# Selective-scan inner loop: two-deep decay and state buffers, regrouped vector work, and a reordered tensor-engine schedule

A Trainium2 kernel in raw Bass, reviewed for correctness before it was run.

## The reference

~~~python
import numpy as np
import jax
import jax.numpy as jnp
def _softmax(x, axis=-1):
    return jax.nn.softmax(x, axis=axis)
def _gelu(x):
    return jax.nn.gelu(x, approximate=True)
def _silu(x):
    return jax.nn.silu(x)
def _sigmoid(x):
    return jax.nn.sigmoid(x)
def _layernorm(x, axis=-1, eps=1e-05):
    m = jnp.mean(x, axis=axis, keepdims=True)
    v = jnp.var(x, axis=axis, keepdims=True)
    return (x - m) / jnp.sqrt(v + eps)
def _scatter_add(tgt, idx, src, axis=0):
    return tgt.at[idx].add(src)
def _segment_sum(src, seg, n):
    return jax.ops.segment_sum(src, seg, n)
kernel_name = 'mk_macaron_d2_jaxref_r8_ca16bf'
def setup_inputs(seed: int=0):
    np.random.seed(seed)
    _w = jnp.asarray
    def _L0_attn_setup():
        import jax, jax.numpy as jnp
        import numpy as np
        B, S, D_IN = (2, 256, 128)
        D_OUT, H, WINDOW = (128, 16, 64)
        HD = D_OUT // H
        key = jax.random.key(seed)
        k1, k2, k3, k4 = jax.random.split(key, 4)
        scale_in = 1.0 / np.sqrt(D_IN)
        scale_out = 1.0 / np.sqrt(D_OUT)
        return {'x': jax.random.normal(k1, (B, S, D_IN), dtype=jnp.float32), 'w_qkv': jax.random.normal(k2, (3 * D_OUT, D_IN), dtype=jnp.float32) * scale_in, 'w_out': jax.random.normal(k3, (D_OUT, D_OUT), dtype=jnp.float32) * scale_out, 'b_out': jax.random.normal(k4, (D_OUT,), dtype=jnp.float32) * scale_out}
    _L0_attn_in = _L0_attn_setup()
    def _L0_ffn_setup():
        import jax, jax.numpy as jnp
        import numpy as np
        B, T, D = (1, 256, 128)
        E, DFF = (8, 512)
        def _gating(logits):
            S, num_e = logits.shape
            gates = jax.nn.softmax(logits.astype(jnp.float32), axis=1)
            idx1 = jnp.argmax(gates, axis=1)
            mask1 = jax.nn.one_hot(idx1, num_e, dtype=jnp.int32)
            logits_ex1 = jnp.where(mask1.astype(bool), -jnp.inf, logits)
            idx2 = jnp.argmax(logits_ex1, axis=1)
            mask2 = jax.nn.one_hot(idx2, num_e, dtype=jnp.int32)
            loc1 = jnp.cumsum(mask1, axis=0) - 1
            loc2 = jnp.cumsum(mask2, axis=0) - 1 + jnp.sum(mask1, axis=0, keepdims=True)
            loc1_s = jnp.sum(loc1 * mask1, axis=1)
            loc2_s = jnp.sum(loc2 * mask2, axis=1)
            g1 = jnp.sum(gates * mask1, axis=1)
            g2 = jnp.sum(gates * mask2, axis=1)
            denom = jnp.maximum(g1 + g2, jnp.finfo(jnp.float32).eps)
            g1, g2 = (g1 / denom, g2 / denom)
            cap = S
            loc1_sc = jax.nn.one_hot(loc1_s, cap, dtype=jnp.float32)
            loc2_sc = jax.nn.one_hot(loc2_s, cap, dtype=jnp.float32)
            combine = (g1[:, None] * mask1)[:, :, None] * loc1_sc[:, None, :] + (g2[:, None] * mask2)[:, :, None] * loc2_sc[:, None, :]
            dispatch_mask = combine != 0
            return (combine.astype(logits.dtype), dispatch_mask)
        key = jax.random.key(seed)
        k1, k2, k3, k4 = jax.random.split(key, 4)
        x = jax.random.normal(k1, (B, T, D), dtype=jnp.float32)
        Wg = jax.random.normal(k2, (D, E), dtype=jnp.float32) * (1.0 / np.sqrt(D))
        w1 = jax.random.normal(k3, (D, DFF), dtype=jnp.float32) * (1.0 / np.sqrt(D))
        w2 = jax.random.normal(k4, (DFF, D), dtype=jnp.float32) * (1.0 / np.sqrt(DFF))
        return {'x': x, 'Wg': Wg, 'w1': w1, 'w2': w2}
    _L0_ffn_in = _L0_ffn_setup()
    def _L1_attn_setup():
        import jax, jax.numpy as jnp
        import numpy as np
        from jax import lax
        D_MODEL = 128
        D_STATE = 16
        D_CONV = 4
        EXPAND = 2
        D_INNER = EXPAND * D_MODEL
        DT_RANK = -(-D_MODEL // 16)
        B, L = (2, 128)
        def _selective_scan(u, delta, a, b, c):
            deltaA = jnp.exp(jnp.einsum('bld,dn->bldn', delta, a))
            deltaBu = jnp.einsum('bld,bln,bld->bldn', delta, b, u)
            def step(h, inp):
                dA_t, dBu_t, c_t = inp
                h = dA_t * h + dBu_t
                y = jnp.einsum('bdn,bn->bd', h, c_t)
                return (h, y)
            h0 = jnp.zeros((u.shape[0], u.shape[2], a.shape[1]), dtype=u.dtype)
            xs = (jnp.moveaxis(deltaA, 1, 0), jnp.moveaxis(deltaBu, 1, 0), jnp.moveaxis(c, 1, 0))
            _, ys = lax.scan(step, h0, xs)
            return jnp.moveaxis(ys, 0, 1)
        key = jax.random.key(seed)
        ks = jax.random.split(key, 10)
        s = 0.02
        x = jax.random.normal(ks[0], (B, L, D_MODEL), dtype=jnp.float32)
        in_proj_w = jax.random.normal(ks[1], (2 * D_INNER, D_MODEL), dtype=jnp.float32) * s
        in_proj_b = jnp.zeros((2 * D_INNER,), dtype=jnp.float32)
        conv_w = jax.random.normal(ks[2], (D_INNER, 1, D_CONV), dtype=jnp.float32) * 0.1
        conv_b = jnp.zeros((D_INNER,), dtype=jnp.float32)
        x_proj_w = jax.random.normal(ks[3], (DT_RANK + 2 * D_STATE, D_INNER), dtype=jnp.float32) * s
        dt_proj_w = jax.random.normal(ks[4], (D_INNER, DT_RANK), dtype=jnp.float32) * s
        dt_proj_b = jnp.zeros((D_INNER,), dtype=jnp.float32)
        A_log = jnp.log(jnp.broadcast_to(jnp.arange(1, D_STATE + 1, dtype=jnp.float32), (D_INNER, D_STATE)))
        D_param = jnp.ones((D_INNER,), dtype=jnp.float32)
        out_proj_w = jax.random.normal(ks[5], (D_MODEL, D_INNER), dtype=jnp.float32) * s
        out_proj_b = jnp.zeros((D_MODEL,), dtype=jnp.float32)
        return dict(x=x, in_proj_w=in_proj_w, in_proj_b=in_proj_b, conv_w=conv_w, conv_b=conv_b, x_proj_w=x_proj_w, dt_proj_w=dt_proj_w, dt_proj_b=dt_proj_b, A_log=A_log, D_param=D_param, out_proj_w=out_proj_w, out_proj_b=out_proj_b)
    _L1_attn_in = _L1_attn_setup()
    def _L1_ffn_setup():
        import jax, jax.numpy as jnp
        import numpy as np
        EPS = 1e-08
        def _ternary_linear(x, w):
            alpha = jnp.mean(jnp.abs(w))
            w_t = jnp.sign(w) * (jnp.abs(w) > 0.5 * alpha).astype(w.dtype)
            w_q = w + jax.lax.stop_gradient(w_t - w)
            d = x.shape[-1]
            rms = jnp.sqrt(jnp.sum(x * x, axis=-1, keepdims=True)) / jnp.sqrt(jnp.asarray(d, x.dtype))
            x_norm = x / (rms + EPS)
            return jnp.einsum('bsd,fd->bsf', x_norm, w_q)
        key = jax.random.key(seed)
        k1, k2, k3 = jax.random.split(key, 3)
        d_model, d_ff = (128, 512)
        B, S = (4, 512)
        x = jax.random.normal(k1, (B, S, d_model), dtype=jnp.float32)
        w_up = jax.random.normal(k2, (d_ff, d_model), dtype=jnp.float32) * 0.02
        w_down = jax.random.normal(k3, (d_model, d_ff), dtype=jnp.float32) * 0.02
        return {'x': x, 'w_up': w_up, 'w_down': w_down}
    _L1_ffn_in = _L1_ffn_setup()
    _d = {'L0_attn_x': _L0_attn_in['x'], 'L0_attn_w_qkv': _L0_attn_in['w_qkv'], 'L0_attn_w_out': _L0_attn_in['w_out'], 'L0_attn_b_out': _L0_attn_in['b_out'], 'L0_ffn_Wg': _L0_ffn_in['Wg'], 'L0_ffn_w1': _L0_ffn_in['w1'], 'L0_ffn_w2': _L0_ffn_in['w2'], 'L1_attn_in_proj_w': _L1_attn_in['in_proj_w'], 'L1_attn_in_proj_b': _L1_attn_in['in_proj_b'], 'L1_attn_conv_w': _L1_attn_in['conv_w'], 'L1_attn_conv_b': _L1_attn_in['conv_b'], 'L1_attn_x_proj_w': _L1_attn_in['x_proj_w'], 'L1_attn_dt_proj_w': _L1_attn_in['dt_proj_w'], 'L1_attn_dt_proj_b': _L1_attn_in['dt_proj_b'], 'L1_attn_A_log': _L1_attn_in['A_log'], 'L1_attn_D_param': _L1_attn_in['D_param'], 'L1_attn_out_proj_w': _L1_attn_in['out_proj_w'], 'L1_attn_out_proj_b': _L1_attn_in['out_proj_b'], 'L1_ffn_w_up': _L1_ffn_in['w_up'], 'L1_ffn_w_down': _L1_ffn_in['w_down']}
    _x0 = _d['L0_attn_x']
    _d['L0_attn_x'] = jax.random.normal(jax.random.fold_in(jax.random.key(seed), 1), (2, 1024, 128), dtype=_x0.dtype)
    del _x0
    return _d
def reference(L0_attn_x, L0_attn_w_qkv, L0_attn_w_out, L0_attn_b_out, L0_ffn_Wg, L0_ffn_w1, L0_ffn_w2, L1_attn_in_proj_w, L1_attn_in_proj_b, L1_attn_conv_w, L1_attn_conv_b, L1_attn_x_proj_w, L1_attn_dt_proj_w, L1_attn_dt_proj_b, L1_attn_A_log, L1_attn_D_param, L1_attn_out_proj_w, L1_attn_out_proj_b, L1_ffn_w_up, L1_ffn_w_down):
    def _L0_attn_ref(x, w_qkv, w_out, b_out):
        import jax, jax.numpy as jnp
        import numpy as np
        B, S, D_IN = (2, 256, 128)
        D_OUT, H, WINDOW = (128, 16, 64)
        HD = D_OUT // H
        b, s, _ = x.shape
        qkv = jnp.einsum('bsi,oi->bso', x, w_qkv)
        q, k, v = jnp.split(qkv, 3, axis=-1)
        def heads(t):
            return t.reshape(b, s, H, HD).transpose(0, 2, 1, 3)
        q, k, v = (heads(q), heads(k), heads(v))
        scores = jnp.einsum('bhqd,bhkd->bhqk', q, k) / jnp.sqrt(jnp.asarray(HD, x.dtype))
        i = jnp.arange(s)[:, None]
        j = jnp.arange(s)[None, :]
        allowed = (j <= i) & (i - j < WINDOW)
        scores = jnp.where(allowed[None, None], scores, jnp.asarray(-jnp.inf, x.dtype))
        attn = jax.nn.softmax(scores, axis=-1)
        ctx = jnp.einsum('bhqk,bhkd->bhqd', attn, v)
        ctx = ctx.transpose(0, 2, 1, 3).reshape(b, s, D_OUT)
        return jnp.einsum('bso,po->bsp', ctx, w_out) + b_out
    def _L0_ffn_ref(x, Wg, w1, w2):
        import jax, jax.numpy as jnp
        import numpy as np
        B, T, D = (1, 256, 128)
        E, DFF = (8, 512)
        def _gating(logits):
            S, num_e = logits.shape
            gates = jax.nn.softmax(logits.astype(jnp.float32), axis=1)
            idx1 = jnp.argmax(gates, axis=1)
            mask1 = jax.nn.one_hot(idx1, num_e, dtype=jnp.int32)
            logits_ex1 = jnp.where(mask1.astype(bool), -jnp.inf, logits)
            idx2 = jnp.argmax(logits_ex1, axis=1)
            mask2 = jax.nn.one_hot(idx2, num_e, dtype=jnp.int32)
            loc1 = jnp.cumsum(mask1, axis=0) - 1
            loc2 = jnp.cumsum(mask2, axis=0) - 1 + jnp.sum(mask1, axis=0, keepdims=True)
            loc1_s = jnp.sum(loc1 * mask1, axis=1)
            loc2_s = jnp.sum(loc2 * mask2, axis=1)
            g1 = jnp.sum(gates * mask1, axis=1)
            g2 = jnp.sum(gates * mask2, axis=1)
            denom = jnp.maximum(g1 + g2, jnp.finfo(jnp.float32).eps)
            g1, g2 = (g1 / denom, g2 / denom)
            cap = S
            loc1_sc = jax.nn.one_hot(loc1_s, cap, dtype=jnp.float32)
            loc2_sc = jax.nn.one_hot(loc2_s, cap, dtype=jnp.float32)
            combine = (g1[:, None] * mask1)[:, :, None] * loc1_sc[:, None, :] + (g2[:, None] * mask2)[:, :, None] * loc2_sc[:, None, :]
            dispatch_mask = combine != 0
            return (combine.astype(logits.dtype), dispatch_mask)
        d_model = x.shape[2]
        xs = x.reshape(-1, d_model)
        logits = xs @ Wg
        combine, dispatch_mask = _gating(logits)
        dispatched = jnp.einsum('sec,sm->ecm', dispatch_mask.astype(jnp.float32), xs)
        expert_out = jax.nn.relu(dispatched @ w1) @ w2
        out = jnp.einsum('sec,ecm->sm', combine, expert_out)
        return out.reshape(x.shape)
    def _L1_attn_ref(x, in_proj_w, in_proj_b, conv_w, conv_b, x_proj_w, dt_proj_w, dt_proj_b, A_log, D_param, out_proj_w, out_proj_b):
        import jax, jax.numpy as jnp
        import numpy as np
        from jax import lax
        D_MODEL = 128
        D_STATE = 16
        D_CONV = 4
        EXPAND = 2
        D_INNER = EXPAND * D_MODEL
        DT_RANK = -(-D_MODEL // 16)
        B, L = (2, 128)
        def _selective_scan(u, delta, a, b, c):
            deltaA = jnp.exp(jnp.einsum('bld,dn->bldn', delta, a))
            deltaBu = jnp.einsum('bld,bln,bld->bldn', delta, b, u)
            def step(h, inp):
                dA_t, dBu_t, c_t = inp
                h = dA_t * h + dBu_t
                y = jnp.einsum('bdn,bn->bd', h, c_t)
                return (h, y)
            h0 = jnp.zeros((u.shape[0], u.shape[2], a.shape[1]), dtype=u.dtype)
            xs = (jnp.moveaxis(deltaA, 1, 0), jnp.moveaxis(deltaBu, 1, 0), jnp.moveaxis(c, 1, 0))
            _, ys = lax.scan(step, h0, xs)
            return jnp.moveaxis(ys, 0, 1)
        x_and_res = x @ in_proj_w.T + in_proj_b
        x_b, res = jnp.split(x_and_res, [D_INNER], axis=-1)
        xc = jnp.transpose(x_b, (0, 2, 1))
        xc = lax.conv_general_dilated(xc, conv_w, window_strides=(1,), padding=[(D_CONV - 1, 0)], dimension_numbers=('NCH', 'OIH', 'NCH'), feature_group_count=D_INNER)
        xc = xc + conv_b[None, :, None]
        x_b = jax.nn.silu(jnp.transpose(xc, (0, 2, 1)))
        x_dbl = x_b @ x_proj_w.T
        delta, b, c = jnp.split(x_dbl, [DT_RANK, DT_RANK + D_STATE], axis=-1)
        delta = jax.nn.softplus(delta @ dt_proj_w.T + dt_proj_b)
        a = -jnp.exp(A_log)
        y = _selective_scan(x_b, delta, a, b, c)
        y = y + x_b * D_param
        y = y * jax.nn.silu(res)
        return y @ out_proj_w.T + out_proj_b
    def _L1_ffn_ref(x, w_up, w_down):
        import jax, jax.numpy as jnp
        import numpy as np
        EPS = 1e-08
        def _ternary_linear(x, w):
            alpha = jnp.mean(jnp.abs(w))
            w_t = jnp.sign(w) * (jnp.abs(w) > 0.5 * alpha).astype(w.dtype)
            w_q = w + jax.lax.stop_gradient(w_t - w)
            d = x.shape[-1]
            rms = jnp.sqrt(jnp.sum(x * x, axis=-1, keepdims=True)) / jnp.sqrt(jnp.asarray(d, x.dtype))
            x_norm = x / (rms + EPS)
            return jnp.einsum('bsd,fd->bsf', x_norm, w_q)
        h = jax.nn.gelu(_ternary_linear(x, w_up), approximate=False)
        return _ternary_linear(h, w_down)
    x = L0_attn_x
    x = x + 0.5 * _L0_ffn_ref(_layernorm(x, axis=-1), L0_ffn_Wg, L0_ffn_w1, L0_ffn_w2)
    x = x + _L0_attn_ref(_layernorm(x, axis=-1), L0_attn_w_qkv, L0_attn_w_out, L0_attn_b_out)
    x = x + 0.5 * _L0_ffn_ref(_layernorm(x, axis=-1), L0_ffn_Wg, L0_ffn_w1, L0_ffn_w2)
    x = x + 0.5 * _L1_ffn_ref(_layernorm(x, axis=-1), L1_ffn_w_up, L1_ffn_w_down)
    x = x + _L1_attn_ref(_layernorm(x, axis=-1), L1_attn_in_proj_w, L1_attn_in_proj_b, L1_attn_conv_w, L1_attn_conv_b, L1_attn_x_proj_w, L1_attn_dt_proj_w, L1_attn_dt_proj_b, L1_attn_A_log, L1_attn_D_param, L1_attn_out_proj_w, L1_attn_out_proj_b)
    x = x + 0.5 * _L1_ffn_ref(_layernorm(x, axis=-1), L1_ffn_w_up, L1_ffn_w_down)
    return x
_drawn_inputs = setup_inputs
def setup_inputs(seed=0):
    import zlib
    import numpy as np
    out = dict(_drawn_inputs(seed))
    spreads = {'L1_attn_in_proj_b': (0.0, 0.8),
     'L1_attn_conv_b': (0.0, 0.8),
     'L1_attn_dt_proj_b': (0.0, 0.8),
     'L1_attn_D_param': (1.0, 0.6),
     'L1_attn_out_proj_b': (0.0, 0.8)}
    factors = {'L0_ffn_Wg': 8.0,
     'L1_attn_in_proj_w': 8.0,
     'L1_attn_conv_w': 8.0,
     'L1_attn_x_proj_w': 8.0,
     'L1_attn_dt_proj_w': 8.0,
     'L1_attn_A_log': 8.0,
     'L1_attn_out_proj_w': 8.0}
    for name, (base, spread) in spreads.items():
        noise = np.random.default_rng([zlib.crc32(name.encode()), seed]).standard_normal(out[name].shape)
        drawn = base * np.exp(spread * noise) if base else spread * noise
        out[name] = jnp.asarray(drawn.astype(out[name].dtype))
    for name, factor in factors.items():
        out[name] = (out[name] * factor).astype(out[name].dtype)
    return out
~~~

## The kernel before

This version passed the check below.

Parts that the change does not touch are left out, as marked.

~~~python
from contextlib import ExitStack
import concourse.bass as bass
from concourse import mybir
F32 = mybir.dt.float32
BF16 = mybir.dt.bfloat16
ALU = mybir.AluOpType
ACT = mybir.ActivationFunctionType
AX = mybir.AxisListType
P = 128
CH = 512
TPC = CH // P
LN_EPS = 1e-5
RMS_EPS = 1e-8
F32_EPS = 1.1920928955078125e-07
MASKED = -1.0e30
FREE = 2
def macaron_kernel(nc, x_in, w_qkvT, w_outT, b_out, Wg, w1, w2, in_wT, in_b, conv_w, conv_b,
                   xp_wT, dt_wT, dt_b, A_log, D_param, op_wT, op_b, upT, downT, out):
    B, L, D = x_in.shape
    T = B * L
    NT = T // P
    NC = T // CH
    TPB = L // P
    E = Wg.shape[1]
    DFF = w1.shape[1]
    KB = DFF // P
    H, HD, WIN = 16, 8, 64
    JG = 4
    HPG = H // JG
    DI = in_wT.shape[1] // 2
    HV = DI // P
    DC = conv_w.shape[1]
    NS = A_log.shape[1]
    RK = dt_wT.shape[0]
    KS3 = 3 * 2 * NS
    x_src = x_in.rearrange("b (t p) d -> p (b t) d", p=P)
    x_dst = out.rearrange("b (t p) d -> p (b t) d", p=P)
    with ExitStack() as ctx:
        def sb(name, shape, dt=F32):
            return ctx.enter_context(nc.sbuf_tensor(name, shape, dt))
        def sem(name):
            return ctx.enter_context(nc.semaphore(name))
# ... lines 43 to 57 left out
        bdt = sb("bdt", [P, HV])
        alog = sb("alog", [P, HV * NS])
        aneg = sb("aneg", [P, HV * NS])
        dpar = sb("dpar", [P, HV])
        wop = sb("wop", [P, HV, P])
        bop = sb("bop", [1, P])
        ident = sb("ident", [P, P])
        identb = sb("identb", [P, P], BF16)
        ones = sb("ones", [P, P])
        mask = sb("mask", [P, NT, P], BF16)
        qmask = sb("qmask", [P, HPG])
        sel = sb("sel", [KS3, 2 * NS, P], BF16)
        diagD = sb("diagD", [P, HV, P])
        half = sb("half", [P, H])
# ... lines 72 to 82 left out
        xn = sb("xn", [P, CH])
        xT = sb("xT", [P, CH])
        hT = sb("hT", [P, KB, CH])
        hsq = sb("hsq", [P, KB, CH])
        top = sb("top", [P, TPC, 8])
        topd = sb("topd", [P, TPC, 8])
        tope = sb("tope", [P, TPC, 8])
        gz = sb("gz", [P, 8, TPC])
        g12 = sb("g12", [P, TPC, 2])
        gn = sb("gn", [P, TPC, 2])
        gs = sb("gs", [P, TPC])
        aw = sb("aw", [P, DFF])
        asum = sb("asum", [P, 2])
        thr = sb("thr", [P, 4])
        xw = sb("xw", [P, P // 2 + P])
        qm = sb("qm", [P, HPG, P])
        kT = sb("kT", [P, P // 2 + P])
        va = sb("va", [P, 2, H, HD + 1])
        ssub = sb("ssub", [P, JG, HPG * P])
        pT = sb("pT", [P, 2, HPG * P])
        smax = sb("smax", [P, H])
        rden = sb("rden", [P, H])
        cx = sb("cx", [P, H, HD])
        cxT = sb("cxT", [P, P])
        xb = sb("xb", [P, 2, HV, DC - 1 + CH])
        cacc = sb("cacc", [P, HV, CH])
        u = sb("u", [P, HV, T])
        g = sb("g", [P, HV, T])
        s3 = sb("s3", [KS3, L], BF16)
        hi3 = sb("hi3", [KS3, L], BF16)
        r3 = sb("r3", [KS3, L])
        xd = sb("xd", [P, L])
        delta = sb("delta", [P, HV, L])
        ea = sb("ea", [P, HV, L])
        eb = sb("eb", [P, HV, L])
        du = sb("du", [P, HV, L])
        dA = sb("dA", [P, HV, L])
        dBu = sb("dBu", [P, HV, L])
        hst = sb("hst", [P, HV, L])
        hC = sb("hC", [P, HV, L])
        Cs = sb("Cs", [P, 2, L])
        bank = [ctx.enter_context(nc.psum_tensor(f"bank{i}", [P, 512], F32)) for i in range(4)]
        bk45 = ctx.enter_context(nc.psum_tensor("bk45", [P, 1024], F32))
        bk67 = ctx.enter_context(nc.psum_tensor("bk67", [P, 1024], F32))
        psT, psD = bk45[:, 0:512], bk45[:, 512:1024]
        psG, psQ = bk67[:, 0:512], bk67[:, 512:1024]
        w_in = sem("w_in")
        x_inp = sem("x_inp")
        w_moe = sem("w_moe")
        set_pool = sem("set_pool")
        set_attn = sem("set_attn")
        set_ssm = sem("set_ssm")
        set_pool_step = sem("set_pool_step")
        set_pe = sem("set_pe")
        set_act = sem("set_act")
        set_dve = sem("set_dve")
        set_dve_step = sem("set_dve_step")
        out_done = sem("out_done")
        def layer_norm_semaphores(name, ternary=False):
            return {
                "stats": sem(name + "_stats"),
                "ln_step": sem(name + "_lnstep"),
                "nscale": sem(name + "_nscale") if ternary else None,
                "veps": sem(name + "_veps"),
                "rstd": sem(name + "_rstd"),
                "xn": sem(name + "_xn"),
                "xpose": sem(name + "_xpose"),
            }
        class Ffn:
            def __init__(self, name, ternary, w_up, w_down, func):
                self.ternary, self.w_up, self.w_down, self.func = ternary, w_up, w_down, func
                self.ln = layer_norm_semaphores(name, ternary)
                self.xn, self.xpose = self.ln["xn"], self.ln["xpose"]
                self.xT = sem(name + "_xT")
                self.up = sem(name + "_up")
# ... lines 158 to 166 left out
                else:
# ... lines 168 to 170 left out
                    self.scale = sem(name + "_scale")
        moe0 = Ffn("moe0", False, w1s, w2s, ACT.Relu)
        moe1 = Ffn("moe1", False, w1s, w2s, ACT.Relu)
        ter0 = Ffn("ter0", True, wup, wdn, ACT.Gelu)
        ter1 = Ffn("ter1", True, wup, wdn, ACT.Gelu)
        at = {k: sem("at_" + k) for k in (
            "xw", "xsh", "qkv", "qk", "v", "s", "max", "sub",
# ... lines 178 to 180 left out
        m2 = {k: sem("m2_" + k) for k in (
            "xp", "s3step", "r3", "xd", "dt", "ea", "eb", "ln", "poolstep", "corr", "dstep", "delta",
            "B", "C", "Cs", "mul", "yg", "op", "xupd")}
        dA_done = [sem(f"dA_done{h}") for h in range(HV)]
        scanned = [sem(f"scanned{h}") for h in range(HV)]
        hC_done = [sem(f"hC_done{h}") for h in range(HV)]
        reduced = [sem(f"reduced{h}") for h in range(HV)]
        def xs(tok0, n):
            return x[:, bass.ds(tok0, n)]
# ... lines 190 to 193 left out
        def carry_wait_pool():
            nc.gpsimd.tensor_tensor(carrier[:, 0:1], half[:, 0:1], half[:, 0:1], ALU.mult)
        def stepper(eng, s, base):
            count = [0]
# ... lines 198 to 202 left out
        LN_DVE = {False: 1, True: 4}
# ... lines 204 to 212 left out
        def ln_apply(dve, r, idx, tok0, nt, ternary):
            dve.wait_ge(r["rstd"], idx + 1)
            scale = powers[:, 0:nt]
            if ternary:
                link = stepper(dve, r["ln_step"], idx * LN_DVE[ternary] + 1)
                link(nc.vector.tensor_tensor(rr[:, 0:nt], powers[:, TPC:TPC + nt], powers[:, 0:nt], ALU.mult))
                carry_wait_vector()
                nc.vector.tensor_scalar(rr[:, 0:nt], rr[:, 0:nt], RMS_EPS, None, ALU.add).then_inc(r["ln_step"], 1)
# ... lines 221 to 223 left out
                scale = nscale[:, 0:nt]
                nc.vector.tensor_tensor(scale, powers[:, 0:nt], sd[:, 0:nt], ALU.mult).then_inc(r["nscale"], 1)
                dve.wait_ge(r["nscale"], idx + 1)
            if not isinstance(idx, int) or idx > 0:
# ... lines 228 to 232 left out
        def ln_pool(pool, r, idx, nt, ternary):
# ... lines 234 to 240 left out
            pool.wait_ge(r["veps"], idx + 1)
            nc.gpsimd.tensor_tensor(powers[:, 0:n], veps[:, 0:n], lnpow[:, 0:n], ALU.pow).then_inc(r["rstd"], 1)
        def ffn_vector(dve, f, before, count):
            dve.wait_ge(before, count)
# ... lines 245 to 266 left out
            def rms(c):
                link = stepper(dve, f.gstep, c * 2)
                dve.wait_ge(f.ssq, c + 1 + FREE)
                nc.vector.tensor_scalar(gz[:, 0, :], psG[:, 0:TPC], 1.0 / DFF, None, ALU.mult).then_inc(f.gsum, 1)
                dve.wait_ge(f.rms, c + 1)
                link(nc.vector.tensor_scalar(gz[:, 2, :], gz[:, 1, :], RMS_EPS, 2.0, ALU.add, ALU.mult))
# ... lines 273 to 297 left out
        def ffn_pool(pool, f):
            def squares(c):
                for k in range(KB):
                    pool.wait_ge(f.h, c * KB + k + 1)
                    if not isinstance(c, int) or c > 0:
                        pool.wait_ge(f.ssq, c + FREE)
                    nc.gpsimd.tensor_tensor(hsq[:, k, :], hT[:, k, :], hT[:, k, :], ALU.mult).then_inc(f.hsq, 1)
            def root(c):
                pool.wait_ge(f.gsum, c + 1)
                nc.gpsimd.tensor_tensor(gz[:, 1, :], gz[:, 0, :], half[:, 0:TPC], ALU.pow).then_inc(f.rms, 1)
            ln_pool(pool, f.ln, 0, TPC, f.ternary)
            ln_pool(pool, f.ln, 1, TPC, f.ternary)
# ... lines 310 to 326 left out
        def ffn_tensor(pe, f):
            def up(c):
                pe.wait_ge(f.xT, c + 1)
                if not f.ternary:
                    if not isinstance(c, int) or c > 0:
                        pe.wait_ge(f.topd, c + FREE)
                    for i in range(TPC):
                        last = nc.tensor.matmul(psG[:, i * 8:(i + 1) * 8], xT[:, i * P:(i + 1) * P], wg[:, :],
                                                start=True, stop=True)
                    last.then_inc(f.logit, 1)
                for k in range(KB):
                    nc.tensor.matmul(bank[k][:, :], f.w_up[:, k * P:(k + 1) * P], xT[:, :],
                                     start=True, stop=True).then_inc(f.up, 1)
            def down(c):
                if not isinstance(c, int) or c > 0:
                    pe.wait_ge(f.xupd, c + FREE)
                for k in range(KB):
                    pe.wait_ge(f.h, c * KB + k + 1)
# ... lines 345 to 369 left out
        def ffn_scalar(act, f):
            def hidden(c):
                for k in range(KB):
                    act.wait_ge(f.up, c * KB + k + 1)
                    nc.scalar.activation(hT[:, k, :], bank[k][:, :], f.func).then_inc(f.h, 1)
            def gate(c):
                act.wait_ge(f.topd, c + 1 + FREE)
                nc.scalar.activation(tope[:, :, :], topd[:, :, :], ACT.Exp).then_inc(f.tope, 1)
            if f.ternary:
                nc.scalar.preload_act_table(f.func)
# ... lines 380 to 393 left out
        def attn_vector(dve):
            dve.wait_ge(moe0.xupd, NC + FREE)
            psO = psD[:, 0:H * (HD + 1)].rearrange("p (h e) -> p h e", e=HD + 1)
            psP = psD[:, 160:160 + P]
# ... lines 398 to 400 left out
            def context(t):
# ... lines 402 to 404 left out
                nc.vector.tensor_tensor(cx[:, :, :], psO[:, :, 0:HD],
                                        rden[:, :].rearrange("p (h o) -> p h o", o=1).to_broadcast([P, H, HD]),
                                        ALU.mult).then_inc(at["cx"], 1)
            def soften(t, j):
                s3d = bank[j][:, :].rearrange("p (a k) -> p a k", a=HPG)
# ... lines 410 to 437 left out
        def attn_tensor(pe):
# ... lines 439 to 442 left out
            def xpose(t):
                pe.wait_ge(at["xn"], t + 1)
                if not isinstance(t, int) or t > 1:
                    pe.wait_ge(at["xupd"], t - 1)
                nc.tensor.transpose(psX, xn[:, 0:P], ident[:, :]).then_inc(at["xpose"], 1)
            def qkv(t):
                pe.wait_ge(at["xw"], t + 1)
# ... lines 450 to 521 left out
            def ctx_t(t):
                pe.wait_ge(at["cx"], t + 1)
                nc.tensor.transpose(psX, cx[:, :, :].rearrange("p h e -> p (h e)"), ident[:, :]).then_inc(at["cxt"], 1)
            def project(t):
                pe.wait_ge(at["cxs"], t + 1)
                nc.tensor.matmul(psP, cxT[:, :], wo[:, :], start=True, stop=False)
                nc.tensor.matmul(psP, ones[0:1, :], bo[0:1, :], start=False, stop=True).then_inc(at["op"], 1)
            xpose(0)
            qkv(0)
# ... lines 531 to 533 left out
        def attn_scalar(act):
# ... lines 535 to 559 left out
            def probs(t, j):
                act.wait_ge(at["sub"], t * JG + j + 1)
                nc.scalar.activation(ssub[:, j, :], ssub[:, j, :], ACT.Exp).then_inc(at["p"], 1)
            def probs_t(t, j):
                act.wait_ge(at["pt"], t * JG + j + 1)
# ... lines 565 to 591 left out
        CPB = L // CH
        PROJ = 2 * HV
        def ssm1_vector(dve):
            dve.wait_ge(ter0.xupd, NC + FREE)
            def ln(c):
                ln_stats(dve, m1, c, c * CH, TPC, False)
                ln_apply(dve, m1, c, c * CH, TPC, False)
            def conv(c, r):
                link = stepper(dve, m1["cstep"], c * (DC - 1))
                dve.wait_ge(m1["xb"], (c + 1) * HV + FREE)
                if not isinstance(c, int) or c > 0:
                    dve.wait_ge(m1["u"], c + FREE)
                for k in range(DC):
                    for h in range(HV):
                        src = xb[:, r, h, k:k + CH]
                        if k == 0:
                            last = nc.vector.tensor_scalar(cacc[:, h, :], src, cw[:, h, k:k + 1], cb[:, h:h + 1],
                                                           ALU.mult, ALU.add)
                        else:
                            last = nc.vector.scalar_tensor_tensor(out=cacc[:, h, :], in0=src, scalar=cw[:, h, k:k + 1],
                                                                  in1=cacc[:, h, :], op0=ALU.mult, op1=ALU.add)
                    if k < DC - 1:
                        link(last)
                last.then_inc(m1["conv"], 1)
            ln(0)
            with dve.Fori(0, B - 1) as b:
                for r in range(CPB):
                    ln(b * CPB + r + 1)
                    conv(b * CPB + r, r)
            c0 = (B - 1) * CPB
            for r in range(CPB):
                if r < CPB - 1:
                    ln(c0 + r + 1)
                conv(c0 + r, r)
        def ssm1_pool(pool):
            with pool.Fori(0, NC) as c:
                ln_pool(pool, m1, c, TPC, False)
        def ssm1_tensor(pe):
            def proj(c):
                pe.wait_ge(m1["xT"], c + 1)
                if not isinstance(c, int) or c > 0:
                    pe.wait_ge(m1["xb"], c * HV + FREE)
                    pe.wait_ge(m1["g"], c + FREE)
                for k in range(PROJ):
                    nc.tensor.matmul(bank[k][:, :], win[:, k * P:(k + 1) * P], xT[:, :],
                                     start=True, stop=True).then_inc(m1["proj"], 1)
            transposes(pe, m1["xn"], m1["xpose"], m1["xT"], 0)
            with pe.Fori(0, NC - 1) as c:
                proj(c)
                transposes(pe, m1["xn"], m1["xpose"], m1["xT"], c + 1)
            proj(NC - 1)
        def ssm1_scalar(act):
            def chunk(c, r, last):
                if r > 0:
                    act.wait_ge(m1["xb"], c * HV + FREE)
                    for h in range(HV):
                        i = nc.scalar.copy(xb[:, r, h, 0:DC - 1], xb[:, r - 1, h, CH:CH + DC - 1])
                for h in range(HV):
                    act.wait_ge(m1["proj"], c * PROJ + h + 1)
                    nc.scalar.activation(xb[:, r, h, DC - 1:], bank[h][:, :], ACT.Identity,
                                         bias=bin_[:, h:h + 1]).then_inc(m1["xb"], 1)
                act.wait_ge(m1["proj"], (c + 1) * PROJ)
                for h in range(HV):
                    i = nc.scalar.activation(g[:, h, bass.ds(c * CH, CH)], bank[HV + h][:, :], ACT.Silu,
                                             bias=bin_[:, HV + h:HV + h + 1])
                i.then_inc(m1["g"], 1)
# ... lines 658 to 664 left out
            copy_xT(act, m1["xpose"], m1["xT"], m1["proj"], 0, 0)
            with act.Fori(0, B - 1) as b:
                for r in range(CPB):
                    chunk(b * CPB + r, r, False)
            for r in range(CPB):
                chunk((B - 1) * CPB + r, r, r == CPB - 1)
        def ssm2_vector(dve):
            with dve.Fori(0, B) as b:
                link = stepper(dve, m2["s3step"], b * 3)
                dve.wait_ge(m2["xd"], b + 1)
                link(nc.vector.tensor_tensor(r3[:, :], bk45[0:KS3, :], hi3[:, :], ALU.subtract))
                nc.vector.tensor_copy(s3[2 * NS:4 * NS, :], r3[2 * NS:4 * NS, :])
                link(nc.vector.tensor_copy(hi3[4 * NS:KS3, :], r3[4 * NS:KS3, :]))
                link(nc.vector.tensor_tensor(s3[4 * NS:KS3, :], r3[4 * NS:KS3, :], hi3[4 * NS:KS3, :], ALU.subtract))
                nc.vector.tensor_copy(s3[0:2 * NS, :], hi3[0:2 * NS, :]).then_inc(m2["r3"], 1)
                link = stepper(dve, m2["dstep"], b * 3)
                dve.wait_ge(m2["ea"], b + 1)
                for h in range(HV):
                    for r in range(CPB):
                        last = nc.vector.tensor_scalar(delta[:, h, r * CH:(r + 1) * CH], bank[h * CPB + r][:, :],
                                                       bdt[:, h:h + 1], 0.0, ALU.add, ALU.max)
                link(last)
                dve.wait_ge(m2["ln"], b + 1)
                link(nc.vector.tensor_tensor(delta[:, :, :], delta[:, :, :], du[:, :, :], ALU.add))
                dve.wait_ge(m2["corr"], b + 1)
                link(nc.vector.tensor_tensor(delta[:, :, :], delta[:, :, :], eb[:, :, :], ALU.add))
                nc.vector.tensor_tensor(du[:, :, :], delta[:, :, :], u[:, :, bass.ds(b * L, L)],
                                        ALU.mult).then_inc(m2["delta"], 1)
                dve.wait_ge(m2["delta"], b + 1)
                carry_wait_vector()
                with dve.Fori(0, NS // 2) as pair:
                    for q in range(2):
                        k = b * NS + pair * 2 + q
                        dve.wait_ge(m2["B"], k + 1)
                        for h in range(HV):
                            nc.vector.tensor_tensor(dBu[:, h, :], bk45[:, :], du[:, h, :], ALU.mult
                                                    ).then_inc(m2["mul"], 1)
                            dve.wait_ge(m2["mul"], k * HV + h + 1 + FREE)
                            dve.wait_ge(dA_done[h], k + 1)
                            dve.wait_ge(hC_done[h], k + FREE)
                            nc.vector.tensor_tensor_scan(hst[:, h, :], dA[:, h, :], dBu[:, h, :], 0.0,
                                                         ALU.mult, ALU.add).then_inc(scanned[h], 1)
                for h in range(HV):
                    dve.wait_ge(reduced[h], (b + 1) * NS + FREE)
                    for r in range(CPB):
                        last = nc.vector.tensor_tensor(hC[:, h, r * CH:(r + 1) * CH], bank[h * CPB + r][:, :],
                                                       g[:, h, bass.ds(b * L + r * CH, CH)], ALU.mult)
                last.then_inc(m2["yg"], 1)
                dve.wait_ge(m2["op"], b + 1)
                nc.vector.tensor_tensor(xs(b * L, L), bk45[:, :], xs(b * L, L), ALU.add).then_inc(m2["xupd"], 1)
        def ssm2_pool(pool):
            with pool.Fori(0, B) as b:
                link = stepper(pool, m2["poolstep"], b)
                pool.wait_ge(m2["eb"], b + 1)
                carry_wait_pool()
                link(nc.gpsimd.tensor_scalar(ea[:, :, :], eb[:, :, :], 1.0, -1.0, ALU.add, ALU.add))
                pool.wait_ge(m2["ln"], b + 1)
                nc.gpsimd.tensor_tensor(eb[:, :, :], eb[:, :, :], ea[:, :, :], ALU.subtract).then_inc(m2["corr"], 1)
                with pool.Fori(0, NS // 2) as pair:
                    for q in range(2):
                        k = b * NS + pair * 2 + q
                        pool.wait_ge(m2["Cs"], k + 1 + FREE)
                        for h in range(HV):
                            pool.wait_ge(scanned[h], k + 1 + FREE)
                            pool.wait_ge(reduced[h], k + FREE)
                            nc.gpsimd.tensor_tensor(hC[:, h, :], hst[:, h, :], Cs[:, q, :], ALU.mult
                                                    ).then_inc(hC_done[h], 1)
        def ssm2_tensor(pe):
            pe.wait_ge(m1["u"], NC + FREE)
            with pe.Fori(0, B) as b:
                pe.wait_ge(m2["xupd"], b + FREE)
                for r in range(CPB):
                    for h in range(HV):
                        last = nc.tensor.matmul(bk45[0:KS3 + RK, r * CH:(r + 1) * CH], wx[:, h, :],
                                                u[:, h, bass.ds(b * L + r * CH, CH)], start=(h == 0), stop=(h == HV - 1))
                last.then_inc(m2["xp"], 1)
                pe.wait_ge(m2["xd"], b + 1)
                for h in range(HV):
                    for r in range(CPB):
                        last = nc.tensor.matmul(bank[h * CPB + r][:, :], wdt[KS3:KS3 + RK, h * P:(h + 1) * P],
                                                xd[KS3:KS3 + RK, r * CH:(r + 1) * CH], start=True, stop=True)
                last.then_inc(m2["dt"], 1)
                pe.wait_ge(m2["r3"], b + 1)
                pe.wait_ge(m2["delta"], b + 1)
                for h in range(HV):
                    for r in range(CPB):
                        nc.tensor.matmul(bank[h * CPB + r][:, :], diagD[:, h, :], u[:, h, bass.ds(b * L + r * CH, CH)],
                                         start=True, stop=False, skip_group_check=True)
                def spread(n):
                    k = b * NS + n
                    pe.wait_ge(m2["mul"], k * HV + FREE)
                    for r in range(CPB):
                        last = nc.tensor.matmul(bk45[:, r * CH:(r + 1) * CH], sel[:, n, :], s3[:, r * CH:(r + 1) * CH],
                                                start=True, stop=True)
                    last.then_inc(m2["B"], 1)
                    pe.wait_ge(m2["Cs"], k + FREE)
                    for r in range(CPB):
                        last = nc.tensor.matmul(bk67[:, r * CH:(r + 1) * CH], sel[:, n + NS, :],
                                                s3[:, r * CH:(r + 1) * CH], start=True, stop=True)
                    last.then_inc(m2["C"], 1)
                def reduce(n):
                    k = b * NS + n
                    for h in range(HV):
                        pe.wait_ge(hC_done[h], k + 1 + FREE)
                        for r in range(CPB):
                            last = nc.tensor.matmul(bank[h * CPB + r][:, :], ident[:, :], hC[:, h, r * CH:(r + 1) * CH],
                                                    start=False, stop=True, skip_group_check=True)
                        last.then_inc(reduced[h], 1)
                spread(0)
                with pe.Fori(0, NS // 2 - 1) as pair:
                    for q in range(2):
                        spread(pair * 2 + q + 1)
                        reduce(pair * 2 + q)
                spread(NS - 1)
                reduce(NS - 2)
                reduce(NS - 1)
                pe.wait_ge(m2["yg"], b + 1)
                for t in range(TPB):
                    o = bk45[:, t * P:(t + 1) * P]
                    nc.tensor.matmul(o, ones[0:1, :], bop[0:1, :], start=True, stop=False)
                    for h in range(HV):
                        last = nc.tensor.matmul(o, hC[:, h, t * P:(t + 1) * P], wop[:, h, :],
                                                start=False, stop=(h == HV - 1))
                last.then_inc(m2["op"], 1)
        def ssm2_scalar(act):
            nc.scalar.preload_act_table_set("natural_log_exp_and_others")
            with act.Fori(0, B) as b:
                act.wait_ge(m2["xp"], b + 1)
                nc.scalar.copy(hi3[:, :], bk45[0:KS3, :])
                nc.scalar.copy(xd[KS3:KS3 + RK, :], bk45[KS3:KS3 + RK, :]).then_inc(m2["xd"], 1)
                act.wait_ge(m2["dt"], b + 1)
                for h in range(HV):
                    for r in range(CPB):
                        last = nc.scalar.activation(ea[:, h, r * CH:(r + 1) * CH], bank[h * CPB + r][:, :], ACT.Abs,
                                                    bias=bdt[:, h:h + 1])
                last.then_inc(m2["ea"], 1)
                act.wait_ge(m2["ea"], b + 1)
                nc.scalar.activation(eb[:, :, :], ea[:, :, :], ACT.Exp, scale=-1.0).then_inc(m2["eb"], 1)
                act.wait_ge(m2["eb"], b + 1)
                nc.scalar.activation(du[:, :, :], eb[:, :, :], ACT.Ln, bias=1.0).then_inc(m2["ln"], 1)
                act.wait_ge(m2["delta"], b + 1)
                with act.Fori(0, NS // 2) as pair:
                    for q in range(2):
                        n = pair * 2 + q
                        k = b * NS + n
                        def decay(h):
                            act.wait_ge(scanned[h], k + FREE)
                            nc.scalar.activation(dA[:, h, :], delta[:, h, :], ACT.Exp,
                                                 scale=aneg[:, bass.ds(n + h * NS, 1)]).then_inc(dA_done[h], 1)
                        decay(0)
                        act.wait_ge(m2["C"], k + 1)
                        for h in range(HV):
                            act.wait_ge(hC_done[h], k - 1 + FREE)
                        nc.scalar.copy(Cs[:, q, :], bk67[:, :]).then_inc(m2["Cs"], 1)
                        for h in range(1, HV):
                            decay(h)
        def weights_vector(dve):
            dve.wait_ge(w_in, 16 * len(loads))
            link = stepper(dve, set_dve_step, 0)
            nc.vector.tensor_reduce(asum[:, 0:1], wup[:, :], AX.X, ALU.add, apply_absolute_value=True)
            link(nc.vector.tensor_reduce(asum[:, 1:2], wdn[:, :, :], AX.XY, ALU.add, apply_absolute_value=True))
            dve.wait_ge(set_act, 1)
            nc.vector.tensor_scalar(aneg[:, :], aneg[:, :], -1.0, None, ALU.mult)
            for h in range(HV):
                nc.vector.tensor_scalar(diagD[:, h, :], ident[:, :], dpar[:, h:h + 1], None, ALU.mult)
            dve.wait_ge(set_pe, 1)
            nc.vector.tensor_scalar(thr[:, 0:2], psG[:, 0:2], 0.5 / (DFF * D), None, ALU.mult)
            link(nc.vector.tensor_scalar(thr[:, 2:4], psG[:, 0:2], -0.5 / (DFF * D), None, ALU.mult))
            for i, w in enumerate((wup[:, :], wdn[:, :, :].rearrange("p k n -> p (k n)"))):
                link(nc.vector.tensor_scalar(aw[:, :], w, thr[:, i:i + 1], None, ALU.is_gt))
                link(nc.vector.scalar_tensor_tensor(out=w, in0=w, scalar=thr[:, 2 + i:3 + i], in1=aw[:, :],
                                                    op0=ALU.is_lt, op1=ALU.subtract))
                last = nc.vector.tensor_scalar(w, w, -1.0, None, ALU.mult)
            last.then_inc(set_dve, 1)
        credited = [m1["xb"], m1["u"], m1["g"], m2["xupd"], m2["mul"], m2["Cs"]] + scanned + hC_done + reduced
        for f in (moe0, moe1, ter0, ter1):
            credited += [f.xupd, f.ssq if f.ternary else f.topd]
        first_loads = [
            (wg[:, :], Wg), (w1s[:, :], w1), (w2s[:, :, :], w2.rearrange("(k p) n -> p k n", p=P)),
        ]
        loads = [
            (wqkv[:, :], w_qkvT), (wo[:, :], w_outT), (bo[:, :], b_out.rearrange("(o n) -> o n", o=1)),
            (wup[:, :], upT), (wdn[:, :, :], downT.rearrange("(k p) n -> p k n", p=P)),
            (win[:, :], in_wT), (bin_[:, :], in_b),
            (cw[:, :, :], conv_w.rearrange("(h p) k -> p h k", p=P)), (cb[:, :], conv_b),
            (wdt[KS3:KS3 + RK, :], dt_wT), (bdt[:, :], dt_b),
            (alog[:, :].rearrange("p (h n) -> p h n", h=HV), A_log.rearrange("(h p) n -> p h n", p=P)),
            (dpar[:, :], D_param),
            (wop[:, :, :], op_wT.rearrange("(h p) n -> p h n", p=P)), (bop[:, :], op_b.rearrange("(o n) -> o n", o=1)),
        ]
        xpv = xp_wT.rearrange("(h p) n -> p h n", p=P)
        for r in range(3):
            loads.append((wx[:, :, r * 2 * NS:(r + 1) * 2 * NS], xpv[:, :, RK:RK + 2 * NS]))
        loads.append((wx[:, :, KS3:KS3 + RK], xpv[:, :, 0:RK]))
        block = ctx.enter_context(nc.Block())
        @block.sync
        def _(sp):
# ... lines 862 to 866 left out
            for s in credited:
                sp.sem_inc(s, FREE)
            for c in range(NC):
                sp.wait_ge(ter1.xupd, c + 1 + FREE)
                sp.dma_start(x_dst[:, c * TPC:(c + 1) * TPC, :],
                             x[:, c * CH:(c + 1) * CH].rearrange("p (t d) -> p t d", d=D)).then_inc(out_done, 16)
            sp.wait_ge(out_done, 16 * NC)
        @block.gpsimd
        def _(pool):
            link = stepper(pool, set_pool_step, 0)
            def select(t, op, fill, base, pattern, mult):
                link(nc.gpsimd.affine_select(out=t, in_=t, compare_op=op, fill=fill, base=base, pattern=pattern,
                                             channel_multiplier=mult))
            link(nc.gpsimd.memset(lnpow[:, 0:TPC], -0.5))
            link(nc.gpsimd.memset(lnpow[:, TPC:], 0.5))
            link(nc.gpsimd.memset(half[:, :], 0.5))
            link(nc.gpsimd.memset(lneps[:, :], LN_EPS))
            link(nc.gpsimd.memset(zeros[:, :], 0.0))
            link(nc.gpsimd.memset(ident[:, :], 0.0))
            select(ident[:, :], ALU.not_equal, 1.0, 0, [[-1, P]], 1)
            nc.gpsimd.memset(ones[:, :], 1.0).then_inc(set_pool, 1)
            ffn_pool(pool, moe0)
            link(nc.gpsimd.memset(identb[:, :], 0.0))
            select(identb[:, :], ALU.not_equal, 1.0, 0, [[-1, P]], 1)
            link(nc.gpsimd.memset(qmask[:, :], HD ** -0.5))
            for j in range(JG):
                select(qmask[32 * j:32 * j + 32, :], ALU.is_ge, 0.0, 0, [[-HD, HPG]], 1)
            for j in range(JG):
                select(qmask[32 * j:32 * j + 32, :], ALU.is_ge, 0.0, HD - 1, [[HD, HPG]], -1)
            link(nc.gpsimd.memset(mask[:, :, :], 0.0))
            for s in range(2):
                select(mask[64 * s:64 * s + 64, :, :], ALU.is_gt, MASKED, 0, [[0, NT], [1, P]], -1)
            for s in range(2):
                select(mask[64 * s:64 * s + 64, :, :], ALU.is_ge, MASKED, 64, [[0, NT], [-1, P]], 1)
            for b in range(B):
                link(nc.gpsimd.memset(mask[0:64, b * TPB, 0:64], MASKED))
            link(nc.gpsimd.memset(xw[:, :], 0.0))
            link(nc.gpsimd.memset(kT[:, :], 0.0))
            nc.gpsimd.memset(va[:, :, :, :], 1.0).then_inc(set_attn, 1)
            attn_pool(pool)
            link(nc.gpsimd.memset(xb[:, :, :, :], 0.0))
            link(nc.gpsimd.memset(sel[:, :, :], 0.0))
            for r in range(2):
                select(sel[:, :, :], ALU.not_equal, 1.0, -2 * NS * r, [[-1, 2 * NS], [0, P]], 1)
            nc.gpsimd.affine_select(out=sel[:, :, :], in_=sel[:, :, :], compare_op=ALU.not_equal, fill=1.0,
                                    base=-4 * NS, pattern=[[-1, 2 * NS], [0, P]],
                                    channel_multiplier=1).then_inc(set_ssm, 1)
            ffn_pool(pool, moe1)
# ... lines 915 to 919 left out
        def _(act):
# ... lines 921 to 924 left out
            act.wait_ge(w_in, 16 * len(loads))
            nc.scalar.activation(aneg[:, :], alog[:, :], ACT.Exp).then_inc(set_act, 1)
            act.wait_ge(set_attn, 1)
            attn_scalar(act)
# ... lines 929 to 946 left out
        def _(pe):
# ... lines 948 to 950 left out
            pe.wait_ge(set_dve_step, 1)
            nc.tensor.matmul(psG[:, 0:2], ones[:, :], asum[:, :], start=True, stop=True).then_inc(set_pe, 1)
            pe.wait_ge(set_dve, 1)
            pe.wait_ge(w_in, 16 * len(loads))
# ... lines 955 to 962 left out
def kernel(**inputs):
# ... lines 964 to 986 left out
    args = [nc.dram_tensor(f"in_{n}_dram", a.shape, _mybir.dt.from_np(a.dtype), kind="ExternalInput").ap()
            for n, a in ins]
    x0 = ins[0][1]
    args.append(nc.dram_tensor("out_dram", x0.shape, _mybir.dt.from_np(x0.dtype), kind="ExternalOutput").ap())
# ... lines 991 to 994 left out
~~~

## The change

The change lets the engines of the state loop run further ahead of one another. The decay factors `dA` and scan states `hst` become two-deep by reusing `ea` and `eb`, which are idle once softplus has finished. The waits on `scanned` and `hC_done` are relaxed by one trip to match. VectorE issues both `dBu` products before the two scans, and TensorE interleaves the two halves of each reduction with the B and C broadcasts, priming two states in advance.

~~~diff
--- before.py
+++ after.py
@@ -115,11 +115,11 @@
         delta = sb("delta", [P, HV, L])
         ea = sb("ea", [P, HV, L])
         eb = sb("eb", [P, HV, L])
         du = sb("du", [P, HV, L])
-        dA = sb("dA", [P, HV, L])
         dBu = sb("dBu", [P, HV, L])
-        hst = sb("hst", [P, HV, L])
+        dA = [sb("dA", [P, HV, L]), ea]
+        hst = [sb("hst", [P, HV, L]), eb]
         hC = sb("hC", [P, HV, L])
         Cs = sb("Cs", [P, 2, L])
         bank = [ctx.enter_context(nc.psum_tensor(f"bank{i}", [P, 512], F32)) for i in range(4)]
         bk45 = ctx.enter_context(nc.psum_tensor("bk45", [P, 1024], F32))
@@ -698,12 +698,13 @@
                         dve.wait_ge(m2["B"], k + 1)
                         for h in range(HV):
                             nc.vector.tensor_tensor(dBu[:, h, :], bk45[:, :], du[:, h, :], ALU.mult
                                                     ).then_inc(m2["mul"], 1)
+                        for h in range(HV):
                             dve.wait_ge(m2["mul"], k * HV + h + 1 + FREE)
                             dve.wait_ge(dA_done[h], k + 1)
-                            dve.wait_ge(hC_done[h], k + FREE)
-                            nc.vector.tensor_tensor_scan(hst[:, h, :], dA[:, h, :], dBu[:, h, :], 0.0,
+                            dve.wait_ge(hC_done[h], k - 1 + FREE)
+                            nc.vector.tensor_tensor_scan(hst[q][:, h, :], dA[q][:, h, :], dBu[:, h, :], 0.0,
                                                          ALU.mult, ALU.add).then_inc(scanned[h], 1)
                 for h in range(HV):
                     dve.wait_ge(reduced[h], (b + 1) * NS + FREE)
                     for r in range(CPB):
@@ -726,9 +727,9 @@
                         pool.wait_ge(m2["Cs"], k + 1 + FREE)
                         for h in range(HV):
                             pool.wait_ge(scanned[h], k + 1 + FREE)
                             pool.wait_ge(reduced[h], k + FREE)
-                            nc.gpsimd.tensor_tensor(hC[:, h, :], hst[:, h, :], Cs[:, q, :], ALU.mult
+                            nc.gpsimd.tensor_tensor(hC[:, h, :], hst[q][:, h, :], Cs[:, q, :], ALU.mult
                                                     ).then_inc(hC_done[h], 1)
         def ssm2_tensor(pe):
             pe.wait_ge(m1["u"], NC + FREE)
             with pe.Fori(0, B) as b:
@@ -749,36 +750,39 @@
                 for h in range(HV):
                     for r in range(CPB):
                         nc.tensor.matmul(bank[h * CPB + r][:, :], diagD[:, h, :], u[:, h, bass.ds(b * L + r * CH, CH)],
                                          start=True, stop=False, skip_group_check=True)
-                def spread(n):
+                def spread_B(n):
                     k = b * NS + n
                     pe.wait_ge(m2["mul"], k * HV + FREE)
                     for r in range(CPB):
                         last = nc.tensor.matmul(bk45[:, r * CH:(r + 1) * CH], sel[:, n, :], s3[:, r * CH:(r + 1) * CH],
                                                 start=True, stop=True)
                     last.then_inc(m2["B"], 1)
+                def spread_C(n):
+                    k = b * NS + n
                     pe.wait_ge(m2["Cs"], k + FREE)
                     for r in range(CPB):
                         last = nc.tensor.matmul(bk67[:, r * CH:(r + 1) * CH], sel[:, n + NS, :],
                                                 s3[:, r * CH:(r + 1) * CH], start=True, stop=True)
                     last.then_inc(m2["C"], 1)
-                def reduce(n):
-                    k = b * NS + n
+                def reduce(n, h):
+                    pe.wait_ge(hC_done[h], b * NS + n + 1 + FREE)
+                    for r in range(CPB):
+                        last = nc.tensor.matmul(bank[h * CPB + r][:, :], ident[:, :], hC[:, h, r * CH:(r + 1) * CH],
+                                                start=False, stop=True, skip_group_check=True)
+                    last.then_inc(reduced[h], 1)
+                for n in range(2):
+                    spread_B(n)
+                    spread_C(n)
+                with pe.Fori(2, NS) as n:
+                    reduce(n - 2, 0)
+                    spread_B(n)
+                    reduce(n - 2, 1)
+                    spread_C(n)
+                for n in range(NS - 2, NS):
                     for h in range(HV):
-                        pe.wait_ge(hC_done[h], k + 1 + FREE)
-                        for r in range(CPB):
-                            last = nc.tensor.matmul(bank[h * CPB + r][:, :], ident[:, :], hC[:, h, r * CH:(r + 1) * CH],
-                                                    start=False, stop=True, skip_group_check=True)
-                        last.then_inc(reduced[h], 1)
-                spread(0)
-                with pe.Fori(0, NS // 2 - 1) as pair:
-                    for q in range(2):
-                        spread(pair * 2 + q + 1)
-                        reduce(pair * 2 + q)
-                spread(NS - 1)
-                reduce(NS - 2)
-                reduce(NS - 1)
+                        reduce(n, h)
                 pe.wait_ge(m2["yg"], b + 1)
                 for t in range(TPB):
                     o = bk45[:, t * P:(t + 1) * P]
                     nc.tensor.matmul(o, ones[0:1, :], bop[0:1, :], start=True, stop=False)
@@ -806,19 +810,16 @@
                 with act.Fori(0, NS // 2) as pair:
                     for q in range(2):
                         n = pair * 2 + q
                         k = b * NS + n
-                        def decay(h):
-                            act.wait_ge(scanned[h], k + FREE)
-                            nc.scalar.activation(dA[:, h, :], delta[:, h, :], ACT.Exp,
+                        for h in range(HV):
+                            act.wait_ge(scanned[h], k - 1 + FREE)
+                            nc.scalar.activation(dA[q][:, h, :], delta[:, h, :], ACT.Exp,
                                                  scale=aneg[:, bass.ds(n + h * NS, 1)]).then_inc(dA_done[h], 1)
-                        decay(0)
                         act.wait_ge(m2["C"], k + 1)
                         for h in range(HV):
                             act.wait_ge(hC_done[h], k - 1 + FREE)
                         nc.scalar.copy(Cs[:, q, :], bk67[:, :]).then_inc(m2["Cs"], 1)
-                        for h in range(1, HV):
-                            decay(h)
         def weights_vector(dve):
             dve.wait_ge(w_in, 16 * len(loads))
             link = stepper(dve, set_dve_step, 0)
             nc.vector.tensor_reduce(asum[:, 0:1], wup[:, :], AX.X, ALU.add, apply_absolute_value=True)
~~~

## The check

The check is the build for the chip, then a run in the instruction-level simulator with its race detector on. The run must end, and the outputs must be finite and agree with the reference within bounds. The ways it can end:

A. it passes
B. a data race: two accesses to the same memory (SBUF, PSUM or DRAM) that nothing orders, a PSUM bank conflict among them
C. a semaphore race: a wait that different increments can meet, or an increment or clear that is not ordered with a wait and can change what the wait sees
D. deadlock or hang: instructions wait on each other for ever, whether the build finds the cycle, the simulator stops, or the run times out
E. NaN or inf turns up in an output or on the way
F. wrong values: finite, but they differ from the reference by more than the check allows
G. a read of memory that was never written or still holds another tile's data, or an access out of bounds
H. the build refuses the kernel: no space, an operand or instruction that the hardware rules do not allow, or a check of the builder such as low-precision accumulation
I. the chip stops the program with an error

## The review, before the run

Sizes: B=2, L=1024, NS=16, HV=2, CPB=2, FREE=2, and k runs from 0 to 31. Credited semaphores start at 2.

**`dA[q]`.** ScalarE writes it at k and the scan at k reads it after `dA_done[h] >= k + 1`. The slot's last reader is scan k-2. The wait `scanned[h], k - 1 + FREE` needs k-1 scans, which are scans 0..k-2. This is exact.

**`hst[q]`.** The scan writes it at k and GpSimd reads it after `scanned[h] >= k+1+FREE`. The earlier reader is the product at k-2. `hC_done[h], k - 1 + FREE` covers products 0..k-2.

**Aliases inside one batch.** `ea` is last read by GpSimd in `eb - ea`, which raises `corr`. VectorE waits for `corr`, then raises `delta`, and ScalarE waits for `delta` before its loop. So writing `dA[1]` into `ea` is ordered. `eb` is last read by VectorE's linked `delta + eb`. ScalarE's `Ln` read of `eb` is covered by `ln`.

**Aliases across batches.** ScalarE rewrites `ea` and `eb` only after `xp`. TensorE raises that after `xupd`, which VectorE raises after `reduced[h] >= (b+1)*NS+FREE`. That count implies all products, and therefore all scans. Both aliases are free by then.

**`Cs` and `bk67`.** The copy at k waits for `C >= k+1` and for products through k-2. `spread_C` waits for copies through k-1. Both are safe.

**`bk45`.** `spread_B(n)` waits for `mul >= 2k+2`, so both products of k-1 have read the bank pair. The product at k waits for `B >= k+1`.

**`hC` and the accumulators.** GpSimd waits for `reduced[h] >= k+FREE`. `reduce(n, h)` waits for `hC_done >= b*NS+n+1+FREE`. Each half still receives states 0..15 in order in its own banks, after the `diagD` matmul with `start=True`. The values do not change.

**Counts.** Per batch `B` and `C` rise 2+14=16 times, and `reduced[h]` rises 14+2=16 times. `mul` rises 32 times, and `scanned[h]` and `hC_done[h]` 16 times each. All match the next batch's bases.

**Deadlock.**
- TensorE at n needs the half-0 product of n-2, both `dBu` products of n-1, the half-1 product of n-2, and copy n-1.
- The `dBu` products of n-1 follow scan n-2, which needs hC products only through n-4.
- Copy n-1 needs C(n-1), already issued, and hC products through n-3.
- The half-1 hC product of n-1 needs `reduce(n-2,1)`, which waits on nothing later.
- At the first trips, the waits at values 1 and 2 are met by the credit, and the tail reductions drain 14 and 15. No cycle appears.

**Semaphore ambiguity.** VectorE's new wait of 1 on `hC_done` and ScalarE's on `scanned` can be met first only by the credit. The competing increments need those waits to pass first.

**Least trusted: `dBu`.** It stays single-buffered. Each product-to-scan read is covered by `mul >= k*HV+h+1+FREE`. The reverse hazard has lost its semaphore cover. Formerly `mul` from the second product came after the first scan in program order, so waiting for it implied that scan had finished. Now `mul` reaches 2k+4 before either scan at k, so `B >= k+2` says nothing about those scans. The next `dBu[:, h, :]` write follows the scan's read by VectorE program order alone.

The Trainium skill's "VectorE: DVE Perf Modes" page describes stale same-engine read-after-write. This case is write-after-read. The skill's "PSUM — Partial Sum Buffer" page calls the VectorE queue strict FIFO, so the older scan consumes its input before the younger product writes. A detector that demands a semaphore even here would report a race.

**Build and numerics.** The diff adds no SBUF allocation, and shapes and dtypes are unchanged. Register-valued indices of `sel` and waits of the form `k - 1 + FREE` were already in use. `Fori(2, NS)` moves the start. No unwritten memory is read.

Chances: A 0.71, B 0.18, C 0.02, D 0.03, E 0.01, F 0.02, G 0.01, H 0.02, I 0.00.

Forecast: A

## The result

The version failed with a data race.

~~~text
RaceCondition: Single-core race (core 0)
WRITE(dBu) without proper synchronization with prior op READ(dBu) which is DVE instruction #701, but this WRITE is only synchronized with DVE instructions through #700.
Prior Instruction I-1994 : DVE TensorScalarPtr wait:S[hC_done0]>=R[DVE_tmp_1982] out=[dt.float32@hst_set:[[2048, 128], [1, 1024]]] in=[dt.float32@dA_set:[[2048, 128], [1, 1024]], 0, dt.float32@dBu_set:[[2048, 128], [1, 1024]]] op0=AluOpType.mult reverse0=False op1=AluOpType.add reverse1=False apply_transpose=False is_tensor_scalar_addr=False is_scalar_tensor_tensor=True is_tensor_tensor_scan=True negate_second_output=False  update:S[scanned0]++1
Current Instruction I-2004 : DVE TensorTensor wait:S[m2_B]>=R[DVE_tmp_2001] out=[dt.float32@dBu_set:[[2048, 128], [1, 1024]]] in=[dt.float32@bk45_set:[[1024, 128], [1, 1024]], dt.float32@du_set:[[2048, 128], [1, 1024]]] op=AluOpType.mult  update:S[m2_mul]++1
~~~

## The repair

A later version passed the same check. Against the failing version:

~~~diff
--- before.py
+++ after.py
@@ -691,18 +691,19 @@
                 nc.vector.tensor_tensor(du[:, :, :], delta[:, :, :], u[:, :, bass.ds(b * L, L)],
                                         ALU.mult).then_inc(m2["delta"], 1)
                 dve.wait_ge(m2["delta"], b + 1)
                 carry_wait_vector()
                 with dve.Fori(0, NS // 2) as pair:
                     for q in range(2):
                         k = b * NS + pair * 2 + q
                         dve.wait_ge(m2["B"], k + 1)
                         for h in range(HV):
+                            dve.wait_ge(scanned[h], k + FREE)
                             nc.vector.tensor_tensor(dBu[:, h, :], bk45[:, :], du[:, h, :], ALU.mult
                                                     ).then_inc(m2["mul"], 1)
                         for h in range(HV):
                             dve.wait_ge(m2["mul"], k * HV + h + 1 + FREE)
                             dve.wait_ge(dA_done[h], k + 1)
                             dve.wait_ge(hC_done[h], k - 1 + FREE)
                             nc.vector.tensor_tensor_scan(hst[q][:, h, :], dA[q][:, h, :], dBu[:, h, :], 0.0,
                                                          ALU.mult, ALU.add).then_inc(scanned[h], 1)
                 for h in range(HV):
~~~

## Why

The fault is in the regrouped VectorE loop. `dBu` has one slot per half, and the change issues both products first and then, under a new `for h in range(HV):`, both scans. Nothing but VectorE program order now stands between a scan's read of `dBu[:, h, :]` and the next state's write to it within a batch.

The earlier version had cover from `mul`. Its order at state k was product 0, scan 0, product 1, scan 1.

- Scan 1 waited for product 1's increment. Product 1 follows scan 0 in program order, so the next write of half 0 was ordered after scan 0.
- At k+1, scan 0 waited for product 0's increment. Product 0 follows scan 1 of k, so the next write of half 1 was ordered too.

That version passed, so the detector accepts a completed later instruction as proof that earlier ones on the engine are done.

In the failing version the order at k is product 0, product 1, scan 0, scan 1, then product 0 of k+1. These are the waits met by that last write:

- Scan 1 of k waits for `mul >= 2k+4`, which product 1 of k satisfies. That proves nothing past product 1.
- `dve.wait_ge(m2["B"], k + 1)` at k+1 asks for k+2. `spread_B(k+1)` waits for `mul >= 2k+4`, again product 1 of k. TensorE's preceding `reduce(n - 2, 0)`, where there is one, reaches only state k-1.
- `dA_done[h]` and `hC_done[h]`, as awaited by the scans of k, lead back to scans through k-2.

So VectorE is known complete only through product 1 of k, the engine instruction just before scan 0. This fits the message: the read is #701 and the write is synchronized only through #700. The prior instruction raises `scanned0` and uses `hst_set` and `dA_set`, so it is the half-0 scan with q = 0. The current one carries the wait on `m2_B`, so it is the first product after that wait. It is therefore the half-0 product of the next state, q = 1. The printed patterns show no offset, and `scanned0` identifies the half. The batch and pair are both 0.

The other half has the same gap. Product 1 of k+1 follows scan 1 of k, product 0 of k+1 carries no wait past product 1 of k, and no wait stands between the two products. The message names one race, so this second one was not seen.

The repair is one line, `dve.wait_ge(scanned[h], k + FREE)`, before each product. With the credit of 2 it is met after k scans of half h, states 0 to k-1. Scan k-1 is the last reader of that slot, so the count is exact. At k = 0 the credit alone meets it. It cannot deadlock by itself, because the awaited scans stand earlier on the same engine and no scan waits for a later product. It supplies the missing completion order for both halves and both batches, so as an ordering it is a real cure. The wait is on VectorE's own semaphore, so it also ends any overlap of a scan's tail with the product two instructions later.

The two-deep `dA` and `hst`, the aliases to `ea` and `eb`, the relaxed `k - 1 + FREE` waits, the `spread_B` and `spread_C` split and the reordered reductions are unchanged in the passing version. They have nothing to do with the fault.

The reading above takes engine instructions only.

## On a chip

Probably only the checker objects: the hazard is a write after a read on one in-order engine, with one other VectorE instruction between the two for each half. The Trainium skill's "VectorE: DVE Perf Modes" page reports stale data for a same-engine read after a write, and says one intervening instruction removes it; it gives no measurement of a write after a read. No run above was on a chip.

## The review in hindsight

The review found the cause and chose another letter. It wrote that the reverse hazard "has lost its semaphore cover", gave the count `2k+4`, and ended "A detector that demands a semaphore even here would report a race." That is the reported race, yet B received 0.18.

The step that went wrong is "The skill's 'PSUM — Partial Sum Buffer' page calls the VectorE queue strict FIFO, so the older scan consumes its input before the younger product writes." That argues about what the chip would likely do. The check asked whether the detector sees an ordering, and it was assumed without checking that the detector accepts program order for a write after a read.

The code pointed the other way. VectorE waits on its own `mul` directly after raising it, and on its own `delta` before the loop, so in these places the kernel does not rely on program order within the engine for a read after a write. The earlier, passing order also covered both `dBu` halves with `mul`, by the very chain the review traced for the first half. A change that removes the only completion evidence between two accesses should have moved most of the weight to B.

The closings for `dA`, `hst`, `Cs`, `hC`, the aliases and the counts agree with the repaired version, which kept those lines and passed.

## What to carry to other kernels

When a loop is regrouped so that all producers run before all consumers, recheck the reverse hazard on every buffer that stays single-deep, even if producer and consumer share an engine. A wait kept for one hazard may have covered another through the place of the awaited instruction in program order; write down which instruction's completion it proves after the move. In this run the race detector did not take same-engine program order as ordering for a write after a read. Here a wait on the last reader's own semaphore, with the count worked out from the credit, closed the gap.
